# A change to a kernel

A Trainium2 kernel in Tile. Each change is traced through the code before it is run; then its result is given, and at the end why.

## The inputs

From the reference program:

~~~python
kernel_name = 'mk_macaron_d1_jaxref_r8_1a96ea'
~~~

The reference program's inputs, by name, type and shape:

~~~text
L0_attn_x: float32 [2, 1024, 128]
L0_attn_W_dkv: float32 [128, 32]
L0_attn_W_uk: float32 [32, 512]
L0_attn_W_uv: float32 [32, 512]
L0_attn_W_dq: float32 [128, 64]
L0_attn_W_uq: float32 [64, 512]
L0_attn_W_qr: float32 [64, 256]
L0_attn_W_kr: float32 [128, 32]
L0_attn_W_out: float32 [512, 128]
L0_attn_idx_wq: float32 [128, 256]
L0_attn_idx_wk: float32 [128, 64]
L0_attn_idx_w: float32 [4]
L0_attn_raw_delta: float32 [16]
L0_ffn_w_qkv: float32 [128, 384]
L0_ffn_w_o: float32 [128, 128]
L0_ffn_g1: float32 [128]
L0_ffn_b1: float32 [128]
L0_ffn_wg: float32 [128, 8]
L0_ffn_w1: float32 [8, 128, 512]
L0_ffn_bb1: float32 [8, 512]
L0_ffn_w2: float32 [8, 512, 128]
L0_ffn_bb2: float32 [8, 128]
L0_ffn_g2: float32 [128]
L0_ffn_b2: float32 [128]
~~~

## The kernel

This version passes the check below. Parts that the changes do not touch are left out, as marked.

~~~python
import math
from contextlib import ExitStack
import numpy as np
import concourse.bass as bass
import concourse.tile as tile
from concourse import mybir
from concourse.bass import ds, ts
from concourse.masks import make_identity
from concourse._compat import with_exitstack
F32 = mybir.dt.float32
BF16 = mybir.dt.bfloat16
I32 = mybir.dt.int32
U32 = mybir.dt.uint32
AF = mybir.ActivationFunctionType
ALU = mybir.AluOpType
AX = mybir.AxisListType
P = 128
B, L, D = 2, 1024, 128
NT = L // P
FH, FD = 16, 8
E, FF = 8, 512
NBLK = 15
NG = 4
H = 8
LW, NR = 64, 32
WIN = 79
SEG = P + WIN
ROW = 64
NEG = -1.0e30
SCALE_F = 1.0 / math.sqrt(FD)
SCALE_A = 96.0 ** -0.5
_C = {}
def _consts():
    cols = []
    def put(name, a):
        a = np.asarray(a, np.float64).reshape(P, -1).astype(np.float32)
        _C[name] = (sum(c.shape[1] for c in cols), a.shape[1])
        cols.append(a)
    p = np.arange(P)
    put("diag", np.where(p[None, :] > p[:, None], NEG, 0.0))
    put("tri", p[:, None] < p[None, :])
    put("diagt", np.where(p[None, :] < p[:, None], NEG, 0.0))
    _C["first"] = (0, sum(c.shape[1] for c in cols))
    theta = 1.0 / 10000.0 ** (2.0 * np.arange(16) / 32.0)
    t = np.arange(NT)[None, :] * P + p[:, None]
    tl = t + np.maximum(t - 63, 0)
    ra = (64 + NR // 2 * (p // 32 % 2)[:, None] + np.arange(NR // 2)) * theta[p % 16][:, None]
    lo = (p % 32 < 16)[:, None]
    put("ra", np.stack([np.where(lo, np.cos(ra), -np.sin(ra)), np.where(lo, np.sin(ra), np.cos(ra))], 2))
    put("rb", np.stack([np.where(lo, -np.sin(ra), -np.cos(ra)), np.where(lo, np.cos(ra), -np.sin(ra))], 2))
    put("rm", (p % 16)[:, None] == np.arange(16)[None, :])
    for nm, pos in (("q", t), ("l", tl)):
        ang = pos[:, :, None] * theta
        put("c" + nm, np.cos(ang))
        put("s" + nm, np.sin(ang))
    a = p // H
    c = np.arange(WIN)
    selm = np.where((p[None, :] // NR) != (a % 4)[:, None], NEG, 0.0)
    locm = np.where((c[None, :] >= a[:, None]) & (c[None, :] <= a[:, None] + 63), 0.0, NEG)
    loc0 = np.where(np.broadcast_to(c[None, :] < LW, (P, WIN)), 0.0, NEG)
    put("mg", np.concatenate([selm, locm, selm, locm], 1))
    put("m0", np.concatenate([selm, loc0, selm, loc0], 1))
    _C["set"] = (0, sum(c.shape[1] for c in cols))
    put("t4", (p[:, None] % 4) == np.arange(4)[None, :])
    put("g4", (p[:, None] // 4) == np.arange(32)[None, :])
    put("io32", np.broadcast_to(np.arange(NR), (P, NR)))
    put("eid", p // 3)
    put("past", np.where(p[None, :] > p[:, None], -3.0e38, 0.0))
    put("io8", np.broadcast_to(np.arange(8), (P, 8)))
    put("io8k", np.broadcast_to(np.tile(np.arange(8) * 128.0, 8), (P, 64)))
    e = np.arange(8)
    put("tri8", np.broadcast_to((e[None, :] < e[:, None]).reshape(-1), (P, 64)))
    put("blk", np.broadcast_to(np.repeat(np.arange(NBLK), 8), (P, NBLK * 8)))
    s = np.arange(96)
    cand = s[None, :] <= p[:, None] - LW
    fut = s[None, :] > np.maximum(p, 63)[:, None]
    put("f0", np.where(cand, 0.0, np.where(fut, -3.0e38, -3.3e38)))
    return np.concatenate(cols, 1)
_CST = _consts()
NC, NSET, NFST = _CST.shape[1], _C["set"][1], _C["first"][1]
@with_exitstack
def kernel_body(ctx: ExitStack, tc: tile.TileContext, x, W_dkv, W_uk, W_uv, W_dq, W_uq, W_qr, W_kr,
                        W_out, idx_wq, idx_wk, idx_w, raw_delta, w_qkv, w_o, g1, b1, wg, w1, bb1, w2, bb2,
                        g2, b2, cst, out, dbg=None):
    nc = tc.nc
    V, S, G, T, SP = nc.vector, nc.scalar, nc.gpsimd, nc.tensor, nc.sync
    def bc(ap, shape, *dims):
        for d_ in dims:
            ap = ap.unsqueeze(d_)
        return ap.broadcast_to(shape)
    def after(inst, last):
        tc.add_manual_dep(inst.ins, last.ins.name,
                          mybir.DependencyInfo(mybir.DependencyClass.Sync, mybir.DependencyReason.DATA), reason="group")
    c1 = ctx.enter_context(tc.tile_pool(name="c1", bufs=1))
    pb = ctx.enter_context(tc.tile_pool(name="pb", bufs=2))
    fa = ctx.enter_context(tc.tile_pool(name="fa", bufs=2))
    dr = ctx.enter_context(tc.tile_pool(name="dr", bufs=2, space=bass.MemoryType.DRAM))
    d1 = ctx.enter_context(tc.tile_pool(name="d1", bufs=1, space=bass.MemoryType.DRAM))
    ps = ctx.enter_context(tc.tile_pool(name="ps", bufs=2, space=bass.MemoryType.PSUM))
    TAG = {}
    KTB, QTB, GTB = 1, 2, 5
    BUFS = {"s": 2, "w": 1, "e": 1, "av": 1, "d": 2, "i": 1}
    state, turns = {"mid": False}, {}
    def free(tag, alone):
        if state["mid"]:
            return tag
        turns[tag] = turns.get(tag, -1) + 1
        return alone[turns[tag] % len(alone)]
    FT = "d"
    WT, XT = "dw", "i"
    PT = "i"
    ET = "e"
    EXPLN = "natural_log_exp_and_others"
    def bank(tag, dt=F32, n=512):
        tag = TAG.get(tag, tag)
        return ps.tile([P, n], dt, tag=tag, name="ps_" + tag, bufs=BUFS[tag])
    GROUPS = [[(0, 2, 1), (2, 2, 1), (4, 2, 1), (6, 2, 1)], [(0, 4, 0), (4, 4, 0)], [(0, 4, 0), (4, 4, 0)],
              [(0, 4, 0), (4, 2, 1), (6, 2, 1)]]
    ALL = [(a, t0, nt, dn) for a in range(4) for t0, nt, dn in GROUPS[a]]
    X = [pb.tile([P, NT, D], F32, tag="X", name=f"X{b}") for b in range(B)]
    def load_x(b, t0, nt):
        SP.dma_start(X[b][:, t0:t0 + nt, :], x[b, P * t0:P * (t0 + nt)].rearrange("(i p) d -> p i d", p=P))
    load_x(0, 0, 2)
    wqkv = fa.tile([P, 2 * D], F32, tag="hh", name="wqkv", bufs=1)
    S.dma_start(wqkv, w_qkv[:, 0:2 * D])
    first = fa.tile([P, 512], F32, tag="hp", name="first", bufs=1)
    S.dma_start(first[:, 0:NFST], cst[:, 0:NFST])
    C = c1.tile([P, NC - NSET], F32, name="C")
    def cc(name):
        o, n = _C[name]
        return C[:, o - NSET:o - NSET + n]
    idf = c1.tile([P, P], F32, name="idf")
    make_identity(nc, idf)
    idb = c1.tile([P, P], BF16, name="idb")
    kst = c1.tile([P, FH // 2, L], BF16, name="kst")
    qz = [[c1.tile([P, 4 * 512], BF16, name=f"qz{j}{n}") for n in range(2)] for j in range(2)]
    def quad(j, k, nt):
        return qz[j][k // 2 % 2][:, 0:4 * P * nt].rearrange("p (u t) -> p u t", u=4)
    onesr = fa.tile([2, L], BF16, tag="oT", name="onesr", bufs=1)
    V.memset(onesr, 1.0)
    zt = fa.tile([P, D], F32, tag="xbT", name="zt")
    V.memset(zt, 0.0)
    for m in range(8):
        G.memset(kst[:, m, :], 0.0)
    for n in range(2):
        for j in range(2):
            (V if n == j == 0 else G).memset(qz[j][n], 0.0)
    S.preload_act_table_set(EXPLN)
    wqk = c1.tile([P, 2, D], F32, name="wqk")
    for k in range(2):
        V.tensor_copy(wqk[:, k, :].rearrange("p (j d m) -> p j d m", j=2, d=FD),
                      wqkv[:, ts(k, D)].rearrange("p (m j d) -> p j d m", j=2, d=FD))
    V.tensor_copy(idb, idf)
    zb = zt.bitcast(BF16)
    qD, kD = {}, {}
    def parts(t0, nt):
        if (t0, nt) not in qD:
            qD[t0, nt] = q_ = d1.tile([7, 2, FD, FH // 2, P * nt], BF16, name=f"qD{t0}{nt}")
            kD[t0, nt] = d1.tile([2, 48, FH // 2, P * nt], BF16, name=f"kD{t0}{nt}")
            SP.dma_start(q_[6].rearrange("j d m (a t) -> (j d m) a t", t=256), bc(zb[:, 0:256], [P, nt // 2, 256], 1))
        return qD[t0, nt], kD[t0, nt]
    diagb = c1.tile([P, P], BF16, name="diagb")
    trib = c1.tile([P, P], BF16, name="trib")
    diagt = c1.tile([P, P], BF16, name="diagt")
    oneb = c1.tile([P, P], BF16, name="oneb")
    wv = c1.tile([P, D], F32, name="wv")
    wo = c1.tile([P, D], F32, name="wo")
    wgs = c1.tile([P, E], F32, name="wgs")
    g1b, b1b, g2b, b2b = (c1.tile([P, D], F32, name=n) for n in ("g1b", "b1b", "g2b", "b2b"))
    iwb = c1.tile([P, 4], F32, name="iwb")
    eb1 = c1.tile([P, 4 * E], F32, name="eb1")
    eb2 = c1.tile([E, D], F32, name="eb2")
    VP = FH * 9
    Vt = [c1.tile([P, NT * VP + 23], F32, name=f"Vt{b}") for b in range(B)]
    xs = [[d1.tile([NBLK * P, D], F32, name=f"xs{b}{g}") for g in range(2)] for b in range(B)]
    ysl = [[d1.tile([NBLK * P, D], F32, name=f"ysl{b}{g}") for g in range(2)] for b in range(B)]
    def prepare_stream():
        for j in range(2):
            SP.dma_start(kst[64 * j + 48:64 * j + 50, :, :], bc(onesr, [2, FH // 2, L], 1))
        load_x(0, 2, 2)
        yield 2.5
        SP.dma_start(wv, w_qkv[:, 2 * D:3 * D])
        V.tensor_copy(diagb, first[:, 0:P])
# ... lines 184 to 198 left out
        ebt = fa.tile([4 * E, P], F32, tag="xbT", name="ebt")
# ... lines 200 to 210 left out
    mgb = c1.tile([P, 2 * SEG], BF16, name="mgb")
    m0b = c1.tile([P, 2 * SEG], BF16, name="m0b")
    WA = c1.tile([P, 288], F32, name="WA")
    WB = c1.tile([P, 288], F32, name="WB")
    iwq = c1.tile([P, 256], F32, name="iwq")
    iwk = c1.tile([P, 2, 64], F32, name="iwk")
    Wvo = c1.tile([P, 2, D], F32, name="Wvo")
    ebs = c1.tile([P, FF + D], BF16, name="ebs")
    tabs = {}
    RM = c1.tile([P, NR // 2, 2, 16], F32, name="RM")
    for nm, n in (("q", NT), ("l", NT)):
        tabs[nm] = (c1.tile([P, n, 16], F32, name="ct" + nm), c1.tile([P, n, 16], F32, name="st" + nm))
    def setup(su):
        bbt = su.tile([E, FF + D], F32, name="bbt")
        SP.dma_start(bbt[:, 0:FF], bb1)
        SP.dma_start(bbt[:, FF:FF + D], bb2)
        bsp = su.tile([E, 3, FF + D], BF16, name="bsp")
# ... lines 228 to 233 left out
        Cs = su.tile([P, NSET - NFST], F32, name="Cs")
        SP.dma_start(Cs, cst[:, NFST:NSET])
        def cs(name):
            o, n = _C[name]
            return Cs[:, o - NFST:o - NFST + n]
# ... lines 239 to 245 left out
        dlt = su.tile([P, 17], F32, name="dlt")
# ... lines 247 to 250 left out
        dl = su.tile([P, 17], F32, name="dl")
# ... lines 252 to 254 left out
        cd = su.tile([P, 17], F32, name="cd")
        sd = su.tile([P, 17], F32, name="sd")
        pih = su.tile([P, 1], F32, name="pih")
        V.memset(pih, math.pi)
        S.activation(sd, dl, AF.Sin, scale=-2.0 * math.pi, bias=pih)
        after(S.preload_act_table_set(EXPLN), S.activation(cd, dl, AF.Sin, scale=-math.pi))
# ... lines 261 to 263 left out
        va = su.tile([64, NR // 2, 2], F32, name="va")
        vb = su.tile([64, NR // 2, 2], F32, name="vb")
# ... lines 266 to 270 left out
        for nm, n in (("q", NT), ("l", NT)):
# ... lines 272 to 274 left out
            tm = su.tile([P, n, 16], F32, name="tm" + nm)
            tn = su.tile([P, n, 16], F32, name="tn" + nm)
# ... lines 277 to 282 left out
        wdq = su.tile([P, 64], F32, name="wdq")
        SP.dma_start(wdq, W_dq)
        wuq = su.tile([64, 512], F32, name="wuq")
        SP.dma_start(wuq, W_uq)
        wqr = su.tile([64, 512], F32, name="wqr")
        SP.dma_start(wqr[:, 0:256], W_qr)
        wuk = su.tile([32, 512], F32, name="wuk")
        SP.dma_start(wuk, W_uk)
        wuv = su.tile([32, 512], F32, name="wuv")
        SP.dma_start(wuv, W_uv)
        wou = su.tile([64, H, D], F32, name="wou")
# ... lines 294 to 296 left out
        wdqT = su.tile([64, P], F32, name="wdqT")
        S.copy(wdqT, pt[0:64, 0:P])
        uqT = su.tile([64, H, 64], F32, name="uqT")
        pt = bank("d")
        for h in range(H):
            T.transpose(pt[0:64, ts(h, 64)], wuq[:, ts(h, 64)], idf[0:64, 0:64])
        S.copy(uqT.rearrange("p h c -> p (h c)"), pt[0:64, :])
        ukT = su.tile([64, H, 32], F32, name="ukT")
        uvT = su.tile([64, H, 32], F32, name="uvT")
        pt = bank("d")
        for h in range(H):
            T.transpose(pt[0:64, ts(h, 32)], wuk[:, ts(h, 64)], idf[0:32, 0:32])
            T.transpose(pt[0:64, ts(8 + h, 32)], wuv[:, ts(h, 64)], idf[0:32, 0:32])
        S.copy(ukT.rearrange("p h c -> p (h c)"), pt[0:64, 0:256])
        S.copy(uvT.rearrange("p h c -> p (h c)"), pt[0:64, 256:512])
        pt = bank("d")
        for h in range(H):
            T.matmul(pt[0:64, ts(h, 32)], uqT[:, h, :], ukT[:, h, :], start=True, stop=True)
        S.copy(wqr[:, 256:512], pt[0:64, 0:256])
        pt = bank("d")
        T.matmul(pt, wdqT, wqr, start=True, stop=True)
        S.copy(WA[:, 0:256], pt[:, 0:256])
        S.copy(WB[:, 0:256], pt[:, 256:512])
        pt = bank("d")
        for h in range(H):
            T.matmul(pt[ts(h % 4, 32), ts(h // 4, P)], uvT[:, h, :], wou[:, h, :], start=True, stop=True)
        S.copy(Wvo.rearrange("p a d -> p (a d)"), pt[:, 0:256])
    def norm(pairs, key, pool=fa):
        n = len(pairs)
        bs = pool.tile([P, 4, 6], F32, tag="bs" + key, name="bs", bufs=1)
        mv = pool.tile([P, 4, 2], F32, tag="mv" + key, name="mv", bufs=1)
        for k, (_, src) in enumerate(pairs):
            V.bn_stats(bs[:, k, :], src)
            V.bn_aggr(mv[:, k, :], bs[:, k, :])
        vr = pool.tile([P, 4], F32, tag="vr" + key, name="vr", bufs=1)[:, 0:n]
        y = pool.tile([P, 4], F32, tag="rs" + key, name="rs", bufs=1)[:, 0:n]
        t_ = pool.tile([P, 4], F32, tag="rt" + key, name="rt", bufs=1)[:, 0:n]
        V.tensor_scalar(vr, mv[:, 0:n, 1], 1e-5, None, ALU.add)
        V.tensor_scalar(y.bitcast(I32), vr.bitcast(I32), -0.5, 1597463007.0, ALU.mult, ALU.add)
        for _ in range(3):
# ... lines 337 to 342 left out
    def turned(dst, src, tag, n=4):
        pt_ = bank(tag)
        for i in range(n):
            T.transpose(pt_[:, ts(i, P)], src(i), idf)
        S.copy(dst[:, 0:P * n], pt_[:, 0:P * n])
    events, clock, pace = {}, [0.0], {}
    def mark(*ev):
        events[ev] = clock[0]
# ... lines 351 to 364 left out
    class Attend:
        def __init__(self, a):
            self.a, self.b = a, a % 2
            self.h = pb.tile([P, NT, D], F32, tag="h", name=f"h{a}")
            self.on = {}
        def project(self, t0, nt):
            b, h, n = self.b, self.h, P * nt
            norm([(h[:, i, :], X[b][:, i, :]) for i in range(t0, t0 + nt)], "p")
            hT = fa.tile([P, 512], F32, tag="hT", name="hT", bufs=1)
# ... lines 374 to 376 left out
            for which in (1, 0):
                pp = bank(PT)
                T.matmul(pp[:, 0:n], wqk[:, which, :], hT[:, 0:n], start=True, stop=True)
                if which or nt > 2:
                    sp_ = fa.tile([P, 3, 512], BF16, tag="sp", name="sp", bufs=1)
                o = 0 if which or nt > 2 else n
                sp, rr = sp_[:, :, o:o + n], pp[:, 0:n]
                S.copy(sp[:, 0, :], pp[:, 0:n])
                V.tensor_tensor(rr, rr, sp[:, 0, :], ALU.subtract)
                V.tensor_copy(sp[:, 1, :], rr)
# ... lines 387 to 397 left out
            for i in range(nt):
                T.matmul(pv[:, ts(i, P)], hT[:, ts(i, P)], wv, start=True, stop=True)
            S.copy(Vt[b][:, t0 * VP:(t0 + nt) * VP].rearrange("p (i h c) -> p i h c", i=nt, c=9)[:, :, :, 0:FD],
                   pv[:, 0:n].rearrange("p (i h d) -> p i h d", i=nt, d=FD))
            yield 1.5
        def keys(self, t0, nt, m0):
            for j in range(2):
                SP.dma_start(kst[64 * j:64 * j + 48, m0:m0 + 4, P * t0:P * (t0 + nt)], kD[t0, nt][j, :, m0:m0 + 4, :])
        def maxima(self, t0, nt, n_, k_):
# ... lines 407 to 409 left out
            mx = fa.tile([P, 2, 4, 4], F32, tag="mx", name="mx")[:, :, :, 0:nt]
# ... lines 411 to 427 left out
        def settle(self, t0, nt, j, q, mx):
# ... lines 429 to 431 left out
            mm = fa.tile([P, 2, 16], BF16, tag="mm", name="mm")[:, :, 0:4 * nt]
# ... lines 433 to 438 left out
            ms = fa.tile([16, 2, P], BF16, tag="ms", name="ms")
# ... lines 440 to 443 left out
        def weigh(self, t0, nt, n_, k_, before):
            j_, m0, N = n_ % 2, 4 * (n_ // 2), P * nt
            q = quad(j_, k_, nt)
            if t0 not in self.on:
                self.on[t0] = fa.tile([P, 4, FH, FD], F32, tag="on", name="on", bufs=2)
# ... lines 449 to 451 left out
            def values(j, off, prs, last):
                for u in range(4):
                    hh = 2 * (m0 + u) + j_
                    m_ = T.matmul(av[32 * u:32 * u + 32, off:N], Vt[self.b][:, VP * j + 9 * hh:VP * j + 9 * hh + 32], prs[u],
                                  start=(j == 0), stop=(j == nk - 1))
                    if u == 0:
                        after(m_, last)
            pend, m = None, 0
            for j in range(nk):
# ... lines 461 to 464 left out
                for u0 in range(0, 4, per):
# ... lines 466 to 471 left out
                    pr = fa.tile([P, 512], F32, tag="pr", name="pr", bufs=PRB)
# ... lines 473 to 486 left out
            oT = fa.tile([P, 512], F32, tag="oT", name="oT", bufs=OTB)
            S.copy(oT[:, 0:N], av[:, 0:N])
            def rest():
                po = bank(free("w", WT))
                for il in range(nt):
                    T.transpose(po[:, ts(il, P)], oT[:, ts(il, P)], idf)
                pv = po[:, 0:N].rearrange("p (i h c) -> p i h c", h=4, c=32)
                rz = fa.tile([P, 4, 4, 1], F32, tag="rz", name="rz")[:, 0:nt]
                V.reciprocal(rz, pv[:, :, :, 8:9])
                h1 = 2 * m0 + j_
                V.tensor_tensor(on[:, :, h1:h1 + 7:2, :], pv[:, :, :, 0:8], rz.broadcast_to([P, nt, 4, FD]), ALU.mult)
            self.rest = rest
        def close(self, t0, nt):
            h4, on = self.h[:, t0:t0 + nt, :], self.on[t0]
            oTn = fa.tile([P, 512], F32, tag="oTn", name="oTn", bufs=1)
            turned(oTn, lambda il: on[:, il].rearrange("p h d -> p (h d)"), ET, nt)
            pw = bank(ET)
            for il in range(nt):
                T.matmul(pw[:, ts(il, P)], oTn[:, ts(il, P)], wo, start=True, stop=True)
            hp = fa.tile([P, 4, D], F32, tag="hp", name="hp", bufs=1)[:, 0:nt]
            V.tensor_tensor(hp, pw[:, 0:P * nt].rearrange("p (i d) -> p i d", d=D), h4, ALU.add)
            norm([(hp[:, il, :], hp[:, il, :]) for il in range(nt)], "c")
            V.tensor_tensor(hp, hp, bc(g1b, [P, nt, D], 1), ALU.mult)
            V.tensor_tensor(h4, hp, bc(b1b, [P, nt, D], 1), ALU.add)
    class Experts:
        def __init__(self, att, t0, nt):
            self.nt, self.h = nt, att.h[:, t0:t0 + nt, :]
            self.xs, self.ysl = xs[att.b][t0 // 4], ysl[att.b][t0 // 4]
        def gate(self):
            h, NG = self.h, self.nt
            self.hT = hT1 = fa.tile([P, 512], F32, tag="oTn", name="hT1", bufs=1)
# ... lines 518 to 521 left out
            lg = fa.tile([P, 4, E], F32, tag="lg", name="lg", bufs=1)[:, 0:NG]
            V.tensor_copy(lg.rearrange("p i e -> p (i e)"), pg[:, 0:NG * E])
            self.lt = lt = fa.tile([P, 4, 8], F32, tag="lt", name="lt", bufs=1)[:, 0:NG]
            ix = fa.tile([P, 4, 8], U32, tag="ix", name="ix", bufs=1)[:, 0:NG]
# ... lines 526 to 528 left out
            fx = fa.tile([P, 4, 2], F32, tag="fx", name="fx", bufs=1)[:, 0:NG]
            V.tensor_copy(fx, ix[:, :, 0:2])
            self.oh = oh = fa.tile([P, 2, 4, E], F32, tag="oh", name="oh", bufs=1)[:, :, 0:NG]
# ... lines 532 to 534 left out
            self.wt = wt = pb.tile([P, 4, 2], F32, tag="wt", name="wt")[:, 0:NG]
# ... lines 536 to 540 left out
        def route(self):
            h, oh = self.h, self.oh
            ab = fa.tile([P, NG + 1, E], BF16, tag="ab", name="ab", bufs=1)
            V.memset(ab[:, NG, :], 0.0)
            V.tensor_tensor(ab[:, 0:NG, :], oh[:, 0], oh[:, 1], ALU.add)
            NE = NG * E
# ... lines 547 to 551 left out
            cn = fa.tile([P, NE + E], F32, tag="cn", name="cn", bufs=1)
            V.tensor_copy(cn, pc[:, 0:NE + E])
            g8 = fa.tile([P, E, 8], F32, tag="g8", name="g8", bufs=1)
            nb = fa.tile([P, E], F32, tag="nb", name="nb", bufs=1)
            sb = fa.tile([P, E], F32, tag="sb", name="sb", bufs=1)
# ... lines 557 to 565 left out
            self.sl = sl = pb.tile([P, 2, NG], I32, tag="sl", name="sl")
            slf = fa.tile([P, 2, NG], F32, tag="slf", name="slf", bufs=1)
# ... lines 568 to 570 left out
            be = fa.tile([P, NBLK, E], F32, tag="be", name="be", bufs=1)
            self.bi = bi = pb.tile([P, NBLK], I32, tag="bi", name="bi")
            bf = fa.tile([P, NBLK], F32, tag="bf", name="bf", bufs=1)
# ... lines 574 to 577 left out
            self.be = bsel = pb.tile([P, NBLK], BF16, tag="bsel", name="bsel")
# ... lines 579 to 583 left out
        def load1(self, kb):
            ev = SP.value_load(self.bi[0:1, kb:kb + 1], min_val=0, max_val=E - 1)
            xb = fa.tile([P, D], F32, tag="xb", name="xb", bufs=2)
            SP.dma_start(xb, self.xs[ts(kb, P), :])
            ew1 = fa.tile([P, FF], F32, tag="ew1", name="ew1", bufs=2)
            SP.dma_start(ew1, w1[ds(ev, 1)].rearrange("e p f -> p (e f)"))
            return kb, ev, xb, ew1
        def load2(self, ev):
            ew2 = fa.tile([P, 4, D], F32, tag="ew2", name="ew2", bufs=2)
            SP.dma_start(ew2, w2[ds(ev, 1)].rearrange("e (c p) d -> p (e c) d", p=P))
            return ew2
        def blocks(self, groups):
            order = [kb for grp in groups for kb in grp]
            nxt = self.load1(order[0])
            for grp in groups:
                hbs, evs = [], []
                for kb in grp:
# ... lines 601 to 606 left out
                    xbT = fa.tile([P, P], F32, tag="xbT", name="xbT")
# ... lines 608 to 613 left out
                    hb = fa.tile([P, FF], F32, tag="hb", name="hb", bufs=HBB)
                    last = S.copy(hb, ph)
                    hbs.append(hb)
                    yield COST["ex1"]
# ... lines 618 to 623 left out
                for n, (kb, hb) in enumerate(zip(grp, hbs)):
# ... lines 625 to 632 left out
                    yb = fa.tile([P, D], F32, tag="yb", name="yb")
# ... lines 634 to 636 left out
        def dense(self, late):
# ... lines 638 to 641 left out
            def take():
                k_[0] += 1
                return bank(banks[k_[0] % len(banks)])
            gw = fa.tile([P, 2, E], F32, tag="gw", name="gw", bufs=1)[:, 0:nt]
            g2_ = fa.tile([P, 2, E], F32, tag="gv", name="gv", bufs=1)[:, 0:nt]
# ... lines 647 to 652 left out
            gT = fa.tile([E, 2 * P], F32, tag="hp", name="gT", bufs=1)
# ... lines 654 to 657 left out
            self.hh = hh = fa.tile([P, 2, D], F32, tag="hd", name="hd", bufs=1)[:, 0:nt]
            V.tensor_tensor(hh, pw[:, 0:n].rearrange("p (i d) -> p i d", d=D), h, ALU.add)
            md = mid[0].md if late else None
            def loads(e):
                if late:
                    ew = md.tile([P, 16, ROW], F32, tag="Gt", name="ew", bufs=GTB).rearrange("p a c -> p (a c)")
                    ew1, ew2 = ew[:, 0:FF], ew[:, FF:2 * FF].rearrange("p (c d) -> p c d", d=D)
                else:
                    ew1 = fa.tile([P, FF], F32, tag="ew1", name="ew1", bufs=2)
                    ew2 = fa.tile([P, 4, D], F32, tag="ew2", name="ew2", bufs=2)
                SP.dma_start(ew1, w1[e])
                SP.dma_start(ew2, w2[e].rearrange("(c p) d -> p c d", p=P))
                return ew1, ew2
            def hidden():
                if late:
                    hb = md.tile([P, 16, ROW], F32, tag="Gt", name="hid", bufs=GTB).rearrange("p a c -> p (a c)")
                    return hb[:, 0:2 * n], hb[:, 512:512 + 2 * n]
                return [fa.tile([P, FF], F32, tag="hb", name="hb", bufs=HBB)[:, 0:2 * n] for _ in range(2)]
# ... lines 676 to 710 left out
        def combine(self):
            h, wt, sl, NG = self.h, self.wt, self.sl, self.nt
            self.hh = hh = fa.tile([P, 4, D], F32, tag="hh", name="hh", bufs=1)
            for i in range(NG):
                yk = []
                for k in range(2):
                    y_ = fa.tile([P, D], F32, tag=f"yk{k}", name="yk", bufs=1)
                    G.indirect_dma_start(out=y_, out_offset=None, in_=self.ysl,
                                         in_offset=bass.IndirectOffsetOnAxis(ap=sl[:, k, i:i + 1], axis=0))
                    yk.append(y_)
                V.scalar_tensor_tensor(hh[:, i, :], yk[0], wt[:, i, 0:1], h[:, i, :], ALU.mult, ALU.add)
                V.scalar_tensor_tensor(hh[:, i, :], yk[1], wt[:, i, 1:2], hh[:, i, :], ALU.mult, ALU.add)
        def last(self):
            hh, NG = self.hh, self.nt
            norm([(hh[:, i, :], hh[:, i, :]) for i in range(NG)], "e")
            V.tensor_tensor(hh, hh, bc(g2b, [P, NG, D], 1), ALU.mult)
            V.tensor_tensor(hh, hh, bc(b2b, [P, NG, D], 1), ALU.add)
            return hh
    outv = out.rearrange("b (i p) d -> b p i d", p=P)
    atts = {}
    def project_stream(groups):
        for c, (a, t0, nt, _) in enumerate(groups):
            if c >= 2:
                yield ("B", c - 2 + AHEAD)
            if a >= 2:
                yield ("M", a - 2, t0 + nt - 1)
                yield ("X", a - 2, 7)
            if t0 == 0:
                atts[a] = Attend(a)
            yield from atts[a].project(t0, nt)
            mark("P", c)
    def scores_stream(groups):
        k, pend = 0, None
        def settle():
            nonlocal pend
            if pend:
                pend[0].settle(*pend[0].tail)
                mark("Q", pend[1])
                pend = None
        for c, (a, t0, nt, _) in enumerate(groups):
# ... lines 751 to 772 left out
    def weigh_stream(groups):
        k, pend = 0, None
        def settle():
            nonlocal pend
            if pend:
                pend[0]()
                mark("W", pend[1])
                pend = None
        for a, t0, nt, _ in groups:
            for n in range(4):
                if ("Q", k) not in events:
                    settle()
                yield ("Q", k)
                if n == 0 and k >= 8:
                    yield ("C", k // 4 - 2)
                yield 2.0
                yield from atts[a].weigh(t0, nt, n, k, settle)
                settle()
                pend = atts[a].rest, k
                if n == 3:
                    settle()
                k += 1
    exps = {}
    def gate_stream(groups):
        for c, (a, t0, nt, dn) in enumerate(groups):
            yield ("W", 4 * c + 3)
            atts[a].close(t0, nt)
            mark("C", c)
            yield COST["close"]
            if c >= 2:
                yield ("K", c - 2)
            exps[c] = m_ = Experts(atts[a], t0, nt)
            m_.gate()
            yield COST["gate"]
            if dn:
                mark("T", c)
                yield ("D", c)
            else:
                m_.route()
                yield COST["route"]
                mark("R", c)
    def put(c, a, t0, nt):
        b = a % 2
        hh = exps[c].last()
        xg = X[b][:, t0:t0 + nt, :]
        if a < 2:
            V.tensor_tensor(xg, hh, xg, ALU.add)
        else:
            V.tensor_tensor(hh, hh, xg, ALU.add)
            SP.dma_start(outv[b, :, t0:t0 + nt, :], hh)
        yield 4.0
        for i in range(t0, t0 + nt):
            mark("X", a, i)
    def expert_stream(groups):
        yield ("S",)
        for c, (a, t0, nt, dn) in enumerate(groups):
            if not dn:
                yield ("R", c)
                yield from exps[c].blocks(CUT)
                exps[c].combine()
                mark("K", c)
                yield COST["comb"]
                yield from put(c, a, t0, nt)
    def dense_stream(groups):
        for c, (a, t0, nt, dn) in enumerate(groups):
            if dn:
                yield ("T", c)
                yield from exps[c].dense(None if a < 2 else LATE[c == len(groups) - 1])
                mark("D", c)
                mark("K", c)
                yield from put(c, a, t0, nt)
    tab = [d1.tile([L, NR, ROW], F32, name=f"tab{b}") for b in range(B)]
    qd = [d1.tile([L, H, 96], F32, name=f"qd{b}") for b in range(B)]
    od = [d1.tile([L, H, 32], F32, name=f"od{b}") for b in range(B)]
    class Middle:
        def __init__(self, md):
            self.md = md
            self.kl = {}
            self.kiT = [md.tile([P, L], F32, name="kiT", bufs=1)] * B
            self.xT = {}
            self.mu = md.tile([P, P + 32], F32, name="muz", bufs=1)
            self.qi = md.tile([P, 2, 2, P], F32, name="qi", bufs=1)
            G.memset(self.mu, 0.0)
            G.memset(self.qi, 0.0)
        def rotate(self, dst, src, ct, st, n):
            md = self.md
            ta = md.tile([P, 9, 2, 16], F32, tag="rta", name="rta", bufs=1)[:, 0:n]
            tb = md.tile([P, 9, 2, 16], F32, tag="rtb", name="rtb", bufs=1)[:, 0:n]
            V.tensor_tensor(ta, src, bc(ct, [P, n, 2, 16], 1, 1), ALU.mult)
            for j in range(2):
                V.tensor_tensor(tb[:, :, j, :], src[:, :, 1 - j, :], bc(st, [P, n, 16], 1), ALU.mult)
            V.tensor_tensor(dst[:, :, 0, :], ta[:, :, 0, :], tb[:, :, 0, :], ALU.subtract)
            V.tensor_tensor(dst[:, :, 1, :], ta[:, :, 1, :], tb[:, :, 1, :], ALU.add)
        def front(self, b, i):
            md, kiT = self.md, self.kiT[b]
            xn = md.tile([P, D], F32, tag="xn", name="xn", bufs=1)
            norm([(xn, X[b][:, i, :])], "m", md)
            xT = self.xT[b, i] = md.tile([P, P], F32, tag="xT", name="xT", bufs=2)
            pt_ = bank(FT)
            T.transpose(pt_[:, 0:P], xn, idf)
            S.copy(xT, pt_[:, 0:P])
            yield 2.0
            pi = bank(FT)
            T.matmul(pi[:, 0:P], iwk.rearrange("p a c -> p (a c)"), xT, start=True, stop=True)
            S.copy(kiT[:, ts(i, P)], pi[:, 0:P])
            pa = bank(FT)
            T.matmul(pa[:, 0:288], xT, WA, start=True, stop=True)
            mu = md.tile([P, 288], F32, tag="mu", name="mu", bufs=1)
            S.activation(mu, pa[:, 0:288], AF.Abs)
            S.activation(mu, mu, AF.Exp, scale=-1.0)
            S.activation(mu, mu, AF.Ln, bias=1.0)
            V.scalar_tensor_tensor(mu, pa[:, 0:288], 0.0, mu, ALU.max, ALU.add)
            yield 2.0
            pq = bank(FT)
            T.matmul(pq[:, 0:288], xT, WB, start=True, stop=True)
            qr = md.tile([P, H, 96], F32, tag="qr", name="qr", bufs=1)
            kl = md.tile([P, 2, 64], F32, tag="kl", name="kl", bufs=1)
            S.copy(qr[:, :, 32:64], pq[:, 0:256].rearrange("p (h c) -> p h c", c=32))
            S.copy(kl[:, 0, 0:32], pq[:, 256:288])
            m4 = mu.rearrange("p (h j f) -> p h j f", j=2, f=16)
            rs_ = md.tile([P, 9, 2, 16], F32, tag="rs_", name="rs_", bufs=1)
            self.rotate(rs_, m4, tabs["q"][0][:, i, :], tabs["q"][1][:, i, :], 9)
            G.tensor_copy(qr[:, :, 0:32], rs_[:, 0:8].rearrange("p h j f -> p h (j f)"))
            self.rotate(qr[:, :, 64:96].rearrange("p h (j f) -> p h j f", f=16), m4[:, 0:8],
                        tabs["l"][0][:, i, :], tabs["l"][1][:, i, :], 8)
            V.tensor_copy(kl[:, 0, 32:64], rs_[:, 8].rearrange("p j f -> p (j f)"))
            V.tensor_copy(kl[:, 1, :], kl[:, 0, :])
            V.tensor_copy(self.mu[:, 32:64], mu[:, 256:288])
            SP.dma_start(qd[b][ts(i, P)], qr)
            yield 2.0
            pm_ = bank(FT)
            for a in range(2):
                T.transpose(pm_[:, ts(a, P)], self.mu[:, 32 * (1 - a):32 * (1 - a) + P], idf)
            muT = md.tile([P, 2, P], F32, tag="muT", name="muT", bufs=1)
            V.tensor_copy(muT.rearrange("p a c -> p (a c)"), pm_[:, 0:2 * P])
            for a in range(2):
                tr = md.tile([P, 16, ROW], F32, tag="tr", name="tr", bufs=1)
                pr_ = bank(FT)
                T.matmul(pr_, muT[:, a, :], RM.rearrange("p r j f -> p (r j f)"),
                         start=True, stop=True)
                S.copy(tr[:, :, 0:32], pr_.rearrange("p (r c) -> p r c", c=32))
                V.tensor_copy(tr[:, :, 32:64], bc(kl[:, 0, 0:32], [P, 16, 32], 1))
                SP.dma_start(tab[b][ts(i, P), 16 * a:16 * a + 16, :], tr)
                yield 2.0
            pt_ = bank(FT)
            T.transpose(pt_[:, 0:P], kl.rearrange("p a c -> p (a c)"), idf)
            KL = self.kl[b, i] = md.tile([P, 64 + P], F32, tag="KL", name="KL", bufs=KLB)
            S.copy(KL[:, 64:64 + P], pt_[:, 0:P])
            if i:
                V.tensor_copy(KL[:, 0:64], self.kl[b, i - 1][:, P:64 + P])
            yield 1.0
        def index(self, b, i):
            md, kiT = self.md, self.kiT[b]
            W = 96 if i == 0 else P * i + 64
            pi = bank("i")
            for k in range(2):
                T.matmul(pi[:, ts(k, P)], iwq[:, ts(k, P)], self.xT[b, i], start=True, stop=True)
            qi = self.qi
            for r in range(2):
                (S.copy if r else V.tensor_copy)(qi[64 * r:64 * r + 64, r], pi[64 * r:64 * r + 64, 0:256].rearrange("p (k c) -> p k c", c=P))
            acc = md.tile([P, L], F32, tag="acc", name="acc", bufs=1)
            for hh in range(4):
                for k0 in range(0, W, 512):
                    n = min(512, W - k0)
                    pi = bank("i")
                    T.matmul(pi[:, 0:n], qi[:, hh % 2, hh // 2, :], kiT[:, k0:k0 + n], start=True, stop=True)
                    R = md.tile([P, 512], F32, tag="R", name="R", bufs=1)
                    S.activation(R[:, 0:n], pi[:, 0:n], AF.Relu)
                    if hh == 0:
                        V.tensor_scalar(acc[:, k0:k0 + n], R[:, 0:n], iwb[:, 0:1], None, ALU.mult)
                    else:
                        V.scalar_tensor_tensor(acc[:, k0:k0 + n], R[:, 0:n], iwb[:, hh:hh + 1], acc[:, k0:k0 + n],
                                               ALU.mult, ALU.add)
                    yield 1.0
            if i == 0:
                V.tensor_tensor(acc[:, 0:W], acc[:, 0:W], cc("f0"), ALU.add)
            else:
                v_ = acc[:, W - P:W]
                V.tensor_tensor(v_, v_, cc("past"), ALU.add)
            iu = md.tile([P, NR], U32, tag="iu", name="iu")
            for r in range(4):
                v8 = md.tile([P, 8], F32, tag="v8", name="v8")
                V.max(v8, acc[:, 0:W])
                V.max_index(iu[:, ts(r, 8)], v8, acc[:, 0:W])
                if r < 3:
                    V.match_replace(acc[:, 0:W], v8, acc[:, 0:W], -3.4e38)
                yield 1.0 + W / 500
            fi = md.tile([P, NR], F32, tag="fi", name="fi")
            V.scalar_tensor_tensor(fi, iu, float(NR), cc("io32"), ALU.mult, ALU.add)
            f4 = md.tile([P, 4, NR], F32, tag="f4", name="f4", bufs=1)
            V.tensor_tensor(f4, bc(fi, [P, 4, NR], 1), bc(cc("t4"), [P, 4, NR], 2), ALU.mult)
            pi = bank("i")
            T.matmul(pi[:, 0:32], f4.rearrange("p a r -> p (a r)"), cc("g4"), start=True, stop=True)
            ia = md.tile([P, 32], I32, tag="ia", name="ia", bufs=4)
            V.tensor_copy(ia, pi[:, 0:32])
            self.ias[b, i] = ia
            yield 1.0
        def gather(self, b, i):
            md, ia = self.md, self.ias[b, i]
            Gh = [md.tile([P, 16, ROW], F32, tag="Gt", name="Gt", bufs=GTB) for _ in range(2)]
            tabf = tab[b][0:P * (i + 1)].rearrange("l r c -> (l r) c")
            for k in range(32):
                G.indirect_dma_start(out=Gh[k // 16][:, k % 16, :], out_offset=None, in_=tabf,
                                     in_offset=bass.IndirectOffsetOnAxis(ap=ia[:, k:k + 1], axis=0))
            return Gh
        def queries(self, b, i):
            md = self.md
            ql = md.tile([P, NT, 64], F32, tag="ql", name="ql", bufs=1)
            src = qd[b][ts(i, P)].rearrange("(k t) h c -> (t h) k c", k=8)
            qs = md.tile([P, NT, 64], F32, tag="qs", name="qs", bufs=1)
            SP.dma_start(qs, src[:, :, 0:64])
            SP.dma_start(ql, src[:, :, 32:96])
            vl = md.tile([WIN, 8, 32], F32, tag="vl", name="vl")
            tv = tab[b][0:1, 0, 32:64]
            RS = NR * ROW
            if i == 0:
                SP.dma_start(vl[:, 0:4, :], bass.AP(tv.tensor, tv.offset, [[RS, WIN], [0, 4], [1, 32]]))
                SP.dma_start(vl[:, 4:8, :], bass.AP(tv.tensor, tv.offset + RS, [[RS, WIN], [16 * RS, 4], [1, 32]]))
            else:
                SP.dma_start(vl, bass.AP(tv.tensor, tv.offset + (P * i - 63) * RS,
                                         [[RS, WIN], [16 * RS, 8], [1, 32]]))
            return qs, ql, vl
        def turn(self, qs, ql):
            md = self.md
            qsT = md.tile([P, 8, 64], F32, tag="qsT", name="qsT", bufs=QTB)
            pt_ = bank("d")
            for k in range(4):
                T.transpose(pt_[:, ts(k, P)], qs[:, 2 * k:2 * k + 2, :].rearrange("p k c -> p (k c)"), idf)
            q3 = qsT.rearrange("p (k e) (g c) -> p k e g c", e=2, g=2)
            p3 = pt_.rearrange("p (k g o c) -> p k g o c", k=4, g=2, o=2)
            for o in range(2):
                for e in range(2):
                    copy = S.copy if e else V.tensor_copy
                    copy(q3[64 * o:64 * o + 64, :, e], p3[64 * e:64 * e + 64, :, :, o])
            qlT = md.tile([P, 4, P], F32, tag="qlT", name="qlT", bufs=QTB)
            turned(qlT.rearrange("p k c -> p (k c)"), lambda k: ql[:, 2 * k:2 * k + 2, :].rearrange("p k c -> p (k c)"), "d")
            return qsT, qlT
        def keysT(self, Gh, kp):
            pk = bank("d")
            for k in range(4):
                g0 = 4 * (4 * (kp // 2) + kp % 2 + 2 * (k // 2)) + 2 * (k % 2)
                T.transpose(pk[:, ts(k, P)], Gh[g0 // 16][:, g0 % 16:g0 % 16 + 2, :].rearrange("p g c -> p (g c)"), idf)
            KT = self.md.tile([P, 4, P], F32, tag="KT", name="KT", bufs=KTB)
            S.copy(KT.rearrange("p k c -> p (k c)"), pk)
            return KT
        def scores(self, b, i, kp, KT, qsT, qlT, zs):
            md, KL = self.md, self.kl[b, i]
            sc = bank("d")
            m_ = m0b if (i == 0 and kp < 2) else mgb
            T.matmul(sc[:, 0:2 * SEG], idb, m_, start=True, stop=False)
            for u in range(2):
                k = 4 * (kp // 2) + kp % 2 + 2 * u
                ws = max(16 * k + 1, 0 if i else 64)
                for g_ in range(4):
                    r, o = 64 * (g_ % 2), 32 * g_
                    T.matmul(sc[o:o + 32, u * SEG:u * SEG + P], qsT[r:r + 64, k, ts(g_ // 2, 32)], KT[r:r + 64, 2 * u + g_ // 2, :],
                             start=False, stop=False)
                r = 64 * (k % 2)
                T.matmul(sc[:, u * SEG + P:(u + 1) * SEG], qlT[r:r + 64, k // 2, :], KL[r:r + 64, ws:ws + WIN],
                         start=False, stop=(u == 1))
            mx2 = md.tile([P, 2], F32, tag="mx2", name="mx2")
            sc3 = sc[:, 0:2 * SEG].rearrange("p (u n) -> p u n", n=SEG)
            V.tensor_reduce(mx2, sc3, AX.X, ALU.max)
            V.tensor_scalar(mx2, mx2, -SCALE_A, None, ALU.mult)
            pe = md.tile([P, 2, SEG], F32, tag="pe", name="pe", bufs=2)
            for u in range(2):
                S.activation(pe[:, u, :], sc3[:, u, :], AF.Exp, bias=mx2[:, u:u + 1], scale=SCALE_A,
                             accum_out=zs[:, 4 * (kp // 2) + kp % 2 + 2 * u:4 * (kp // 2) + kp % 2 + 2 * u + 1])
            return pe
        def values(self, kp, Gh, vl, pe, os_):
            md = self.md
            pp = bank("d")
            for u in range(2):
                T.transpose(pp[:, ts(u, P)], pe[:, u, 0:P], idf)
                T.transpose(pp[0:WIN, ts(2 + u, P)], pe[:, u, P:SEG], idf)
            pT = md.tile([P, 2, P], F32, tag="pT", name="pT", bufs=1)
            V.tensor_copy(pT.rearrange("p u c -> p (u c)"), pp[:, 0:256])
            pL = md.tile([WIN, 2, P], F32, tag="pL", name="pL", bufs=1)
            S.copy(pL.rearrange("p u c -> p (u c)"), pp[0:WIN, 256:512])
            po = pp
            for u in range(2):
                k = 4 * (kp // 2) + kp % 2 + 2 * u
                T.matmul(po[:, ts(u, 32)], pL[:, u, :], vl[:, k, :], start=True, stop=False)
                for q_ in range(4):
                    T.matmul(po[32 * q_:32 * q_ + 32, ts(u, 32)], pT[:, u, 32 * q_:32 * q_ + 32],
                             Gh[k // 4][:, 4 * k % 16 + q_, 32:64], start=False, stop=True)
            k = 4 * (kp // 2) + kp % 2
            V.tensor_copy(os_[:, k:k + 3:2, :], po[:, 0:64].rearrange("p (k c) -> p k c", c=32))
        def part(self, b, i, os_, zs):
            V.reciprocal(zs, zs)
            V.tensor_tensor(os_, os_, bc(zs, [P, 8, 32], 2), ALU.mult)
            SP.dma_start(od[b][ts(i, P)].rearrange("(k t) h c -> (t h) k c", k=8), os_)
        def finish(self, b, i):
            md, Xb = self.md, X[b]
            oi = md.tile([P, H * 32], F32, tag="oi", name="oi", bufs=1)
            SP.dma_start(oi, od[b][ts(i, P)].rearrange("t h c -> t (h c)"))
            pt_ = bank("d")
            for a in range(2):
                T.transpose(pt_[:, ts(a, P)], oi[:, ts(a, P)], idf)
            onT = md.tile([P, 2, P], F32, tag="onT", name="onT", bufs=1)
            S.copy(onT.rearrange("p a c -> p (a c)"), pt_[:, 0:256])
            px = bank("d")
            for a in range(2):
                T.matmul(px[:, 0:D], onT[:, a, :], Wvo[:, a, :], start=(a == 0), stop=(a == 1))
            V.tensor_tensor(Xb[:, i, :], px[:, 0:D], Xb[:, i, :], ALU.add)
        ias = {}
    mid = []
    def setup_stream():
        yield 20.0
        with tc.tile_pool(name="su", bufs=1) as su:
            setup(su)
        mid.append(Middle(ctx.enter_context(tc.tile_pool(name="md", bufs=2, reuse_waits="tile"))))
        mark("S")
    def front_stream(batches):
        yield ("S",)
        k = 0
        for b in batches:
            for i in range(NT):
                yield ("X", b, i)
                if b != batches[0]:
                    yield ("I", batches[0], NT - 1)
                if k >= 2:
                    yield ("I", batches[(k - 2) // 8], (k - 2) % 8)
                if k >= KLB:
                    yield ("L", batches[(k - KLB) // 8], (k - KLB) % 8)
                yield from mid[0].front(b, i)
                mark("F", b, i)
                k += 1
    def index_stream(batches):
        k = 0
        for b in batches:
            for i in range(NT):
                yield ("F", b, i)
                if k >= 3:
                    yield ("G", batches[(k - 3) // 8], (k - 3) % 8)
                yield from mid[0].index(b, i)
                mark("I", b, i)
                k += 1
    def attend_stream(batches):
# ... lines 1112 to 1115 left out
        def step(new=None):
# ... lines 1117 to 1122 left out
            if turned_:
                q, kp, KT = turned_
                scored = (q, kp, m_.scores(q["b"], q["i"], kp, KT, q["qs"], q["ql"], q["z"]))
                if kp == 3:
                    mark("L", q["b"], q["i"])
# ... lines 1128 to 1136 left out
        def close():
            q = done.pop(0)
            m_.finish(q["b"], q["i"])
            mark("M", q["b"], q["i"])
        def flush():
            while turned_ or scored:
                yield from step()
            while done:
                yield 2.0
                close()
        for b in batches:
            for i in range(NT):
# ... lines 1149 to 1156 left out
                q["o"] = m_.md.tile([P, 8, 32], F32, tag="os_", name="os_", bufs=2)
                q["z"] = m_.md.tile([P, 8], F32, tag="zs", name="zs", bufs=2)
# ... lines 1159 to 1165 left out
    PRB, HBB = 4, 5
    AHEAD = 1
    LATE = [("i", "e"), ("s", "w", "i", "e")]
    CUT = [range(k, k + 5) for k in range(0, NBLK, 5)]
    KLB = 4
    LAG, SKEW, OTB = 2, 2, 1
    PACE = {1: 1.0, 2: 1.0, 3: 1.0, 4: 1.0, 5: 1.0, 6: 1.0, 7: 1.0, 8: 1.0, 9: 1.0, 10: 1.0}
    COST = {"mx": 0.8, "wg": 0.8, "close": 9.0, "gate": 5.0, "route": 12.0, "comb": 8.0, "ex1": 3.5, "ex2": 2.0, "dn1": 3.0, "dn2": 2.5, "kp": 4.0, "kq": 3.0}
    ab = [q for q in ALL if q[0] < 2 or not dbg]
# ... lines 1175 to 1189 left out
_INS = ['L0_attn_x', 'L0_attn_W_dkv', 'L0_attn_W_uk', 'L0_attn_W_uv', 'L0_attn_W_dq', 'L0_attn_W_uq', 'L0_attn_W_qr',
# ... lines 1191 to 1193 left out
_OUTS = [((2, 1024, 128), 'float32')]
def kernel(**inputs):
# ... lines 1196 to 1202 left out
    for name in _INS:
        a = _np.ascontiguousarray(inputs[name])
        arrays[f"in_{name}_dram"] = a
        args.append(nc.dram_tensor(f"in_{name}_dram", a.shape, _mybir.dt.from_np(a.dtype), kind="ExternalInput").ap())
    arrays["in_cst_dram"] = _CST
    args.append(nc.dram_tensor("in_cst_dram", _CST.shape, _mybir.dt.from_np(_CST.dtype), kind="ExternalInput").ap())
    for i, (shape, dtype) in enumerate(_OUTS):
        dt = _mybir.dt.from_np(_np.dtype(dtype))
        args.append(nc.dram_tensor(f"out_{i}_dram", shape, dt, kind="ExternalOutput").ap())
# ... lines 1212 to 1217 left out
~~~

## The check

Each version is built for the chip and then run in the instruction-level simulator with its race detector on. The run must end, and the outputs must be finite and agree with the reference within bounds. A version can fail by a data race, a semaphore race, a deadlock, NaN or inf, wrong values, a read of memory that it has not written, or a refusal by the build. The simulator fills memory that was never written with NaN and refuses most reads of bytes that still belong to an earlier tile. Tile gives a tile its slot at its first write; tiles of one tag take their slots in the order in which the code first writes them, while other ready work may be reordered; a deadlock over slots is found when the kernel is built. The race detector takes semaphore waits and drains, with what follows from them, as order. Queue order serves between TensorE's matmuls and transposes, except in the row-tile case below; on another engine it does not order a compute instruction's write after an earlier compute instruction's read, whatever the distance. It also counts as data races, when nothing orders them, two engines on one PSUM bank and 32-partition quadrant, reads included; two matmuls from different row tiles of one tiling mode into one bank and quadrant; and two Pool instructions in which different Q7 cores both read or both write the same 16 partitions, the cores being counted from each operand's start partition. A wait on an engine's compute instruction covers its earlier compute instructions. Most reads of SBUF or PSUM bytes last written under another tensor's name are refused, padding included.

## Change 1, to the kernel above

~~~diff
--- before.py
+++ after.py
@@ -98,7 +98,7 @@
     d1 = ctx.enter_context(tc.tile_pool(name="d1", bufs=1, space=bass.MemoryType.DRAM))
     ps = ctx.enter_context(tc.tile_pool(name="ps", bufs=2, space=bass.MemoryType.PSUM))
     TAG = {}
-    KTB, QTB, GTB = 1, 2, 5
+    KTB, QTB, GTB = 1, 2, 4
     BUFS = {"s": 2, "w": 1, "e": 1, "av": 1, "d": 2, "i": 1}
     state, turns = {"mid": False}, {}
     def free(tag, alone):
@@ -852,6 +852,9 @@
             self.xT = {}
             self.mu = md.tile([P, P + 32], F32, name="muz", bufs=1)
             self.qi = md.tile([P, 2, 2, P], F32, name="qi", bufs=1)
+            self.turns, self.qsT = 0, [md.tile([P, 8, 2, 64], F32, name="qsT", bufs=1) for _ in range(2)]
+            for q_ in self.qsT:
+                G.memset(q_, 0.0)
             G.memset(self.mu, 0.0)
             G.memset(self.qi, 0.0)
         def rotate(self, dst, src, ct, st, n):
@@ -994,16 +997,17 @@
             return qs, ql, vl
         def turn(self, qs, ql):
             md = self.md
-            qsT = md.tile([P, 8, 64], F32, tag="qsT", name="qsT", bufs=QTB)
+            self.turns += 1
+            qsT = self.qsT[self.turns % 2]
             pt_ = bank("d")
             for k in range(4):
                 T.transpose(pt_[:, ts(k, P)], qs[:, 2 * k:2 * k + 2, :].rearrange("p k c -> p (k c)"), idf)
-            q3 = qsT.rearrange("p (k e) (g c) -> p k e g c", e=2, g=2)
+            q3 = qsT.rearrange("p (k e) o (g c) -> p k e o g c", e=2, g=2)
             p3 = pt_.rearrange("p (k g o c) -> p k g o c", k=4, g=2, o=2)
             for o in range(2):
                 for e in range(2):
                     copy = S.copy if e else V.tensor_copy
-                    copy(q3[64 * o:64 * o + 64, :, e], p3[64 * e:64 * e + 64, :, :, o])
+                    copy(q3[64 * o:64 * o + 64, :, e, o], p3[64 * e:64 * e + 64, :, :, o])
             qlT = md.tile([P, 4, P], F32, tag="qlT", name="qlT", bufs=QTB)
             turned(qlT.rearrange("p k c -> p (k c)"), lambda k: ql[:, 2 * k:2 * k + 2, :].rearrange("p k c -> p (k c)"), "d")
             return qsT, qlT
@@ -1024,8 +1028,8 @@
                 k = 4 * (kp // 2) + kp % 2 + 2 * u
                 ws = max(16 * k + 1, 0 if i else 64)
                 for g_ in range(4):
-                    r, o = 64 * (g_ % 2), 32 * g_
-                    T.matmul(sc[o:o + 32, u * SEG:u * SEG + P], qsT[r:r + 64, k, ts(g_ // 2, 32)], KT[r:r + 64, 2 * u + g_ // 2, :],
+                    o = 32 * g_
+                    T.matmul(sc[o:o + 32, u * SEG:u * SEG + P], qsT[:, k, g_ % 2, ts(g_ // 2, 32)], KT[:, 2 * u + g_ // 2, :],
                              start=False, stop=False)
                 r = 64 * (k % 2)
                 T.matmul(sc[:, u * SEG + P:(u + 1) * SEG], qlT[r:r + 64, k // 2, :], KL[r:r + 64, ws:ws + WIN],
~~~

### Trace

1. The hunks in diff order.
- `KTB, QTB, GTB = 1, 2, 4`: tag "Gt" in pool md drops from 5 to 4 slots of 16 × 64 × 4 = 4096 bytes. It is used by `gather` and by the late dense `loads` and `hidden`.
- `Middle.__init__`: two tiles [P, 8, 2, 64] F32, both `name="qsT", bufs=1`, no `tag=`, each cleared by a Pool memset, plus the counter `self.turns`.
- `turn`: the rotating `tag="qsT"` tile with 2 buffers goes; `self.qsT[self.turns % 2]` is used instead. The copies write `q3[..., :, e, o]`.
- `scores`: the stationary operand becomes `qsT[:, k, g_ % 2, ts(g_ // 2, 32)]` and the moving operand `KT[:, 2 * u + g_ // 2, :]`, both on 128 partitions.

2. Space. Before, qsT took 2 × 8 × 64 × 4 = 4096 bytes per partition. If the new pair has two slots, it takes 2 × 8 × 2 × 64 × 4 = 8192, which is 4096 more. Gt gives back 4096. The net is 0 bytes, so the build has the room it had. If the pair has one slot, the total is 4096 smaller. Space closes either way, though the count of slots is now a question of its own (step 6).

3. Is the new layout right? The tile viewed as "p (k e) o (g c)" has axes k = 4, e = 2, o = 2, g = 2, c = 32. `q3[64*o:64*o+64, :, e, o]` has shape [64, 4, 2, 32]. The source `p3[64*e:64*e+64, :, :, o]` is [64, k, g, c], the same shape. For g_ = 0, the matmul takes o = 0, columns 0 to 31: rows 0 to 63 hold the query of group 0 and rows 64 to 127 are zero. For g_ = 3, it takes o = 1, columns 32 to 63: rows 64 to 127 hold group 3 and rows 0 to 63 are zero. The old code read `KT[64:128, 2*u+1, :]` for g_ = 3. The new one reads all rows of that same slice, with the upper half multiplied by zero. The sums are equal, provided KT is finite.

4. Is KT finite in all 128 rows? `S.copy(KT.rearrange("p k c -> p (k c)"), pk)` writes the full tile from four full 128 × 128 transposes of gathered data, so zero times KT is zero. The halves of qsT that no copy writes are `[0:64, :, 1, :]` and `[64:128, :, 0, :]`. They depend wholly on `G.memset(q_, 0.0)` and on the tile staying alive under its own name. That holds only if each of the two tiles keeps its bytes.

5. The matmul operands. The stationary operand is 128 × 32, the moving one 128 × 128, and the output is 32 partitions at `o = 32 * g_` by 128 columns in a bank. The start partitions are 0, and the output starts at 0, 32, 64 or 96, all legal column positions. The accumulation still follows `T.matmul(sc[:, 0:2 * SEG], idb, m_, start=True, stop=False)` with 2 × 207 = 414 columns inside 512. The group matmuls used to run on rows 0 to 63 or 64 to 127 and now use every row. The local matmul keeps `r = 64 * (k % 2)`: for a given kp, k and k + 2 have the same parity, so both local ones use one row tile. The change introduces no new pair of row tiles.

6. Which slots do the two persistent tiles get? They are made by `[md.tile([P, 8, 2, 64], F32, name="qsT", bufs=1) for _ in range(2)]`. Tiles of one tag share `bufs` slots, and the default tag comes from the name. The kernel supports this: `qz` uses `name=f"qz{j}{n}"`, `Vt` uses `name=f"Vt{b}"`, and in `setup` the loop variable `tm` uses `name="tm" + nm`. Each pair of such tiles that must coexist in a bufs=1 pool has its own name. `g1b, b1b, g2b, b2b` come from a generator where only `name=n` differs. The only same-name persistent list, `[md.tile(..., name="kiT", bufs=1)] * B`, makes one tile. Here the comprehension calls `md.tile` twice with identical name and bufs=1, so both requests land on one slot.

7. What does one slot do? Call the tiles q0 and q1. The first write to q0 is the first `G.memset(q_, 0.0)`, which takes the slot. The first write to q1 is the second memset, which needs q0's release. A release depends on every access to its tile. Trip 1 of `turn` has `self.turns` = 1, so it uses q1; trip 2 uses q0; trip 3 uses q1; with two batches of NT = 8 the count reaches 16, which uses q0. So q0's release needs the copies and scores of turns 2, 4, ..., 16.

8. Can turns 2 to 16 proceed while q1 waits? Turn 1 writes q1 by `copy(q3[...], p3[...])`, with `pt_ = bank("d")` as source. That bank cannot be released until q1 exists. Turn 1's scores read q1 too, and the `sc` bank they fill is also tag "d". `BUFS` gives "d" two slots, and tiles of one tag are first written in code order. Turn 16's `pt_` comes many "d" tiles after turn 1's, and turn 1's work behind q1 ends up holding both slots (its `pt_`, and a later `pk` whose copy waits for the one `KT` slot that turn 1's scores read), so it needs one of them released. The chain is: q1's memset waits for q0's release; q0's release waits for turn 16; turn 16 waits for a bank that turn 1's work holds; turn 1's copies and scores wait for q1's memset. That is a closed cycle. If `TAG` remaps "d" in omitted lines, the fixed buffering of a shared bank tag still leaves turn 1's `pt_` ahead of later ones.

9. Does another ordering break the cycle, for instance q1 wholly first? No, since the memsets are in list order, q0 then q1. Reordering ready instructions does not help because q1's first write is never ready. Even without banks, the frame's own flow links the turns: rotating tiles such as `qlT` with QTB = 2 and `KT` with one slot need turn 1's scores before they are released, and turn 1's scores read q1.

10. Does the Gt cut add a second hazard? One gather holds two tiles, so four slots hold two frames, or one frame plus late `ew` and `hid`. Late dense asks for `ew` and `hid`, whose lifetimes depend on lines left out, as do the gather lead and the lag in `attend_stream`. No cycle can be formed from the printed lines, and none is claimed.

11. The memsets themselves. `G.memset` on F32 SBUF is legal on Pool. The copies read PSUM on S and V and write 4-byte data to SBUF, with matching source and output shapes, also legal.

12. Weighing. The arithmetic, layout and space close. The fault that stands is the pair of same-name, bufs=1 tiles that must live together. It is met while the build assigns slots, before any value is computed, and does not depend on the schedule. Stale or unzeroed halves would matter only if the builder gave both one address without waiting, which its release rule excludes. The doubt left is whether the builder gives untagged same-name tiles separate slots. The forecast is a deadlock over the qsT slot, found at build.

Verdict before the run: it deadlocks (chance of passing: 8 in 100).

### Result

The version deadlocked.

~~~text
DeadlockException: Deadlock detected!
Tile ab_11079 (needed by I-11080, InstMemset from kernel.py::544) is waiting for a slot of tag 'ab' (without tag= or offset=, a tile's tag is its name) of pool 'fa' (bufs=1); all of that tag's slots are held by ab_7976.
Tile qsT_670 (needed by I-672, InstMemset from kernel.py::857) is waiting for a slot of tag 'qsT' (without tag= or offset=, a tile's tag is its name) of pool 'md' (bufs=1); all of that tag's slots are held by qsT_669.
Tile ps_d_3019 (needed by I-3020, InstMatmult from kernel.py::1026) is waiting for a slot of tag 'd' of pool 'ps' (bufs=2); all of that tag's slots are held by ps_d_2880, ps_d_3012.
Tile KT_3017 (needed by I-3018, InstTensorCopy from kernel.py::1020) is waiting for a slot of tag 'KT' (without tag= or offset=, a tile's tag is its name) of pool 'md' (bufs=1); all of that tag's slots are held by KT_2923.
Tile ew2_4301 (needed by I-4303, InstDMACopy from kernel.py::669) is waiting for a slot of tag 'ew2' (without tag= or offset=, a tile's tag is its name) of pool 'fa' (bufs=2); all of that tag's slots are held by ew2_4201, ew2_4215.
Tile xn_4229 (needed by I-4251, InstTensorScalarPtr from kernel.py::342) is waiting for a slot of tag 'xn' (without tag= or offset=, a tile's tag is its name) of pool 'md' (bufs=1); all of that tag's slots are held by xn_3930.
Tile ew1_4558 (needed by I-4560, InstDMACopy from kernel.py::668) is waiting for a slot of tag 'ew1' (without tag= or offset=, a tile's tag is its name) of pool 'fa' (bufs=2); all of that tag's slots are held by ew1_4214, ew1_4300.
Tile ps_w_8470 (needed by I-8471, InstMatmult from kernel.py::468) is waiting for a slot of tag 'w' of pool 'ps' (bufs=1); all of that tag's slots are held by ps_w_8459.
Tile on_7294 (needed by I-8466, InstTensorTensor from kernel.py::497) is waiting for a slot of tag 'on' (without tag= or offset=, a tile's tag is its name) of pool 'fa' (bufs=2); all of that tag's slots are held by on_3330, on_5623.
[cut]
~~~

## Trying a fix

Steps 6 to 8 found this fault. The message's second line is theirs: `qsT_670`, needed by the memset I-672 at line 857, waits for tag 'qsT' of pool 'md' (bufs=1), held by `qsT_669`. Each of the two lasting tiles needs a name, and so a slot, of its own.

~~~diff
--- before.py
+++ after.py
@@ -853,5 +853,5 @@
             self.mu = md.tile([P, P + 32], F32, name="muz", bufs=1)
             self.qi = md.tile([P, 2, 2, P], F32, name="qi", bufs=1)
-            self.turns, self.qsT = 0, [md.tile([P, 8, 2, 64], F32, name="qsT", bufs=1) for _ in range(2)]
+            self.turns, self.qsT = 0, [md.tile([P, 8, 2, 64], F32, name=f"qsT{j}", bufs=1) for j in range(2)]
             for q_ in self.qsT:
                 G.memset(q_, 0.0)
~~~

With names `qsT0` and `qsT1` each memset takes a slot of its own, so the wait between the two tiles is gone. The pair takes 8192 bytes per partition, 4096 more than the old rotating tiles, and the fourth-slot limit of Gt returns 4096, so the space total is unchanged. The risk left is Gt with 4 slots: two gathered frames, or one with late `ew` and `hid`, may deadlock through lines left out. Chance of passing: 77 in 100.

The patched version passed the check.

The run confirms that two names end the wait between the memsets, and that the space and the four "Gt" slots suffice in this check; the patched version was not run on a chip. The patch cures the fault and gives up no part of the change. "Each of the two lasting tiles needs a name" is too strong: one name with `bufs=2` also gives two slots. The printed lines show no other such pair.

## Why change 1 failed

With no `tag=` or `offset=`, a tile's tag is its name, as the message says, and a slot is released only after every access to the tile that holds it. Two tiles that must live together therefore need two slots. Before the change, `turn` made a fresh tile each time under `tag="qsT"` with `bufs=QTB`, QTB = 2, so no tile had to outlast later ones.

On a chip. The build stops while the instructions are being ordered, so no program exists and nothing reaches a chip.

The trace in hindsight. Steps 6 to 8 decided it, and they hold. The recounts hold too: 4096 bytes before, 8192 for two slots, 4096 given back by "Gt"; turn 1 takes index 1 and turn 16 index 0.

The message settles step 12's doubt about whether untagged tiles of one name share a slot. The patched version keeps GTB = 4, the wider matmuls and the zero-filled halves, so the questions of steps 3, 4, 5 and 10 close for this check. Step 7's sixteen turns and step 8's bank chain rest partly on `attend_stream`, whose calls to `turn` are left out; the message does not name the turns, so that the waiting "d" bank and `KT` belong to this chain is likely, not shown.

To carry over. When several tiles that must live together are built in a list or loop, check that each has its own tag (its name, where no `tag=` or `offset=` is given), or that `bufs` covers them all. If not, with `bufs=1`, the second tile's first write waits for the last use of the first; follow whether that last use depends on the second.
